# A change to a kernel

A Trainium2 kernel in raw Bass. Each change is traced through the code before it is run; then its result is given, and at the end why.

## The inputs

From the reference program:

~~~python
kernel_name = 'mk_gnn_resnorm_d4_gnn_r32_e3b3e5'
~~~

The reference program's inputs, by name, type and shape:

~~~text
x: float32 [3125, 64]
src: int32 [103125]
dst: int32 [103125]
edge_type_8: int32 [103125]
node_vec1: float32 [3125, 1]
L0_gnn_W1_out: float32 [64, 64]
L0_gnn_W1_back: float32 [64, 64]
L0_gnn_W2_out: float32 [64, 64]
L0_gnn_W2_back: float32 [64, 64]
L1_gnn_W1: float32 [128, 128]
L1_gnn_b1: float32 [128]
L1_gnn_W2: float32 [128, 64]
L1_gnn_b2: float32 [64]
L2_gnn_l1_wq: float32 [64, 128]
L2_gnn_l1_bq: float32 [128]
L2_gnn_l1_wk: float32 [64, 128]
L2_gnn_l1_bk: float32 [128]
L2_gnn_l1_wv: float32 [64, 128]
L2_gnn_l1_bv: float32 [128]
L2_gnn_l1_ws: float32 [64, 64]
L2_gnn_l1_bs: float32 [64]
L2_gnn_l2_wq: float32 [64, 128]
L2_gnn_l2_bq: float32 [128]
L2_gnn_l2_wk: float32 [64, 128]
L2_gnn_l2_bk: float32 [128]
L2_gnn_l2_wv: float32 [64, 128]
L2_gnn_l2_bv: float32 [128]
L2_gnn_l2_ws: float32 [64, 64]
L2_gnn_l2_bs: float32 [64]
L3_gnn_weight: float32 [2, 8, 64, 64]
L3_gnn_root: float32 [2, 64, 64]
L3_gnn_bias: float32 [2, 64]
~~~

## The kernel

This version passes the check below. Parts that the changes do not touch are left out, as marked.

~~~python
import concourse.bass as bass
from concourse import mybir
from concourse.alu_op_type import AluOpType as ALU
from contextlib import ExitStack, contextmanager
import itertools
F32 = mybir.dt.float32
I32 = mybir.dt.int32
I16 = mybir.dt.int16
F16 = mybir.dt.float16
BF16 = mybir.dt.bfloat16
U16 = mybir.dt.uint16
ACT = mybir.ActivationFunctionType
AX = mybir.AxisListType
ds = bass.ds
P = 128
N = 3125
E = 103125
# ... lines 18 to 20 left out
NP = W * P
TAIL = N - (W - 1) * P
T = -(-E // P)
CH = -(-T // P)
NT = CH * P
FULL_T = E // P
LAST_T = E - FULL_T * P
CN = 16
HC = 3 * D + 2
NO_NODE = 4000.0
CUT = 512
# ... lines 32 to 39 left out
NEG = -1e30
_serial = itertools.count()
class Own:
    def __init__(self, eng, sem):
        self.eng, self.sem, self.base, self.n = eng, sem, 0, 0
    def at(self, base):
        self.base, self.n = base, 0
# ... lines 47 to 49 left out
    def wait(self):
        self.eng.wait_ge(self.sem, self.base + self.n)
# ... lines 52 to 54 left out
def wait_alone(eng, sem, value, passed):
    eng.wait_ge(sem, value)
    eng.sem_inc(passed, 1)
# ... lines 58 to 60 left out
    def sem(self, name):
        self.sems.append(self.nc.alloc_semaphore(name))
        return self.sems[-1]
# ... lines 64 to 68 left out
def allocate(nc, ctx):
    k = Kept(nc)
    def sb(name, shape, dt):
        return ctx.enter_context(nc.sbuf_tensor(name, shape, dt))
# ... lines 73 to 76 left out
    k.src_t = sb("src_t", [P, NT], F32)
    k.dst_t = sb("dst_t", [P, NT], F32)
    k.msg_row = sb("msg_row", [P, NT], I32)
    k.typ = sb("typ", [P, NT], F32)
# ... lines 81 to 92 left out
    k.cnt_windows = NP // CN
    k.cnt_fixed = 4
    k.cnt_row = sb("cnt_row", [1, k.cnt_windows, 4], I32)
    k.cnt_spans = nc.dram_tensor("count_spans", [k.cnt_windows, 4], I32).ap()
    k.rounds = nc.dram_tensor("neighbour_rounds", [W, 4], I32).ap()
    k.rounds_row = sb("rounds_row", [1, W, 4], I32)
    k.ways = nc.dram_tensor("neighbour_ways", [1, 4], I32).ap()
    k.at = nc.dram_tensor("count_rows", [W, P, NP], BF16).ap()
    k.a = nc.dram_tensor("count_panels", [W, P, W, P], BF16).ap()
    k.packed = nc.dram_tensor("type_panels", [W, P, W, P], U16).ap()
# ... lines 103 to 108 stand in the diff
    k.agg = sb("agg", [P, W, 2, D], F32)
    k.parts = sb("parts", [P, W, 2, HC], BF16)
def allocate_edges(nc, ctx, k):
    sb = lambda n, s, d: ctx.enter_context(nc.sbuf_tensor(n, s, d))
    k.p = sb("p", [P, W, 2 * D], F32)
def allocate_attention(nc, ctx, k):
    sb = lambda n, s, d: ctx.enter_context(nc.sbuf_tensor(n, s, d))
    k.qt = sb("qt", [P, NP], F32)
    k.kt = sb("kt", [P, NP], F32)
    k.va = sb("va", [P, W, 2 * D], F32)
def allocate_relations(nc, ctx, k):
    sb = lambda n, s, d: ctx.enter_context(nc.sbuf_tensor(n, s, d))
    k.hp = sb("hp", [P, W, NREL, HC], BF16)
def prepare(nc, k, x, src, dst, edge_type, node_vec1):
    with ExitStack() as ctx:
        sb = lambda n, s, d: ctx.enter_context(nc.sbuf_tensor(n, s, d))
        sem = lambda n: k.sem(n)
# ... lines 126 to 128 left out
        rowf = sb("rowf", [P, NT], F32)
        tp = [ctx.enter_context(nc.psum_tensor(f"tp{j}", [P, 2 * CUT], F32)) for j in range(3)]
        blank, loaded, consts, floats, turned, kept = map(
            sem, ("blank", "loaded", "consts", "floats", "turned", "kept"))
        own_v, own_p = map(sem, ("prep_own", "prep_own_p"))
# ... lines 134 to 138 left out
        def _(sp):
# ... lines 140 to 150 left out
            sp.dma_start(k.vec[:, 0:W - 1],
                         node_vec1[0:(W - 1) * P, :].rearrange("(w p) a -> p (w a)", p=P),
                         allow_slow_non_contiguous=True).then_inc(loaded, 16)
            sp.dma_start(k.vec[0:TAIL, W - 1:W], node_vec1[(W - 1) * P:N, :]).then_inc(loaded, 16)
        @block.gpsimd
        def _(pool):
# ... lines 157 to 163 left out
            own.did(pool.memset(k.identb[:, :], 0.0))
            own.did(pool.memset(k.tri[:, :], 1.0))
            own.wait()
            for m in (k.ident, k.identb):
                pool.affine_select(out=m[:, :], in_=m[:, :], compare_op=ALU.not_equal, fill=1.0, base=0,
                                   pattern=[[-1, P]], channel_multiplier=1).then_inc(consts, 1)
            pool.affine_select(out=k.tri[:, :], in_=k.tri[:, :], compare_op=ALU.is_gt, fill=0.0, base=0,
                               pattern=[[1, P]], channel_multiplier=-1).then_inc(consts, 1)
            pool.iota(k.iota_p[:, :], pattern=[[1, P]], base=0, channel_multiplier=0,
# ... lines 173 to 178 stand in the diff
            v.wait_ge(loaded, 16 * 13)
            for j in range(3):
                v.tensor_copy(rawf[j][:, :, :], raw[j][:, :, :]).then_inc(floats, 1)
            v.wait_ge(floats, 2)
            v.tensor_reduce(t_min[:, :], rawf[1][:, :, :], AX.X, ALU.min)
            v.tensor_reduce(t_max[:, :], rawf[1][:, :, :], AX.X, ALU.max)
            for j, out in enumerate((k.src_t, k.dst_t, k.typ)):
                v.wait_ge(turned, j + 1)
                v.tensor_copy(out[:, :], tp[j][:, 0:NT]).then_inc(kept, 1)
            v.wait_ge(kept, 3)
            own.do(v.scalar_tensor_tensor(rowf[:, :], k.typ[:, :], float(NP), k.src_t[:, :], ALU.mult, ALU.add))
# ... lines 190 to 198 left out
def span_tables(nc, k, name, nodes, least, fixed, table, row_out):
    with ExitStack() as ctx:
        sb = lambda n, s, d: ctx.enter_context(nc.sbuf_tensor(f"{name}_{n}", s, d))
        sem = lambda n: k.sem(f"{name}_{n}")
        count = k.cnt_windows // 2
        lo = sb("lo", [count, 2], F32)
        hi = sb("hi", [count, 2], F32)
        hit = sb("hit", [count, 2, NT], F32)
        far = sb("far", [count, 2, NT], F32)
        place = sb("place", [count, NT], F32)
        ones = sb("ones", [count, count], F32)
        bound = sb("bound", [count, 4, 2], F32)
        row = sb("row", [count, 2, 4], I32)
        bc = [ctx.enter_context(nc.psum_tensor(f"{name}_bc{j}", [count, 2 * CUT], F32)) for j in range(2)]
        before_ps = ctx.enter_context(nc.psum_tensor(f"{name}_before", [count, CUT], F32))
        consts, spread, own_v, counted, before, tabled, stored = map(
            sem, ("consts", "spread", "own", "counted", "before", "tabled", "stored"))
        block = ctx.enter_context(nc.Block())
        @block.gpsimd
        def _(pool):
            pool.iota(lo[:, :], pattern=[[count * nodes, 2]], base=0, channel_multiplier=nodes,
                      allow_small_or_imprecise_dtypes=True).then_inc(consts, 1)
            pool.iota(hi[:, :], pattern=[[count * nodes, 2]], base=nodes - 1, channel_multiplier=nodes,
                      allow_small_or_imprecise_dtypes=True).then_inc(consts, 1)
# ... lines 223 to 228 stand in the diff
                for c in range(CH):
                    last = pe.matmul(bc[j][:, c * P:(c + 1) * P], t[:, c:c + 1].broadcast_to([P, count]),
                                     k.ident[:, :], start=True, stop=True, skip_group_check=True)
                last.then_inc(spread, 1)
            pe.wait_ge(counted, 1)
            pe.matmul(before_ps[:, 0:1], k.tri[0:count, 0:count], bound[:, 2, 0:1], start=True, stop=True)
            pe.matmul(before_ps[:, 1:2], ones[:, :], bound[:, 2, 0:1], start=True, stop=False)
            pe.matmul(before_ps[:, 1:2], k.tri[0:count, 0:count], bound[:, 2, 1:2], start=False,
                      stop=True).then_inc(before, 1)
        @block.vector
        def _(v):
            own = Own(v, own_v)
            v.wait_ge(consts, 4)
            v.wait_ge(spread, 2)
            for j in range(2):
                own.did(v.tensor_scalar(far[:, j, :], bc[0][:, 0:NT], lo[:, j:j + 1], None, ALU.is_ge))
            own.wait()
            for j in range(2):
                own.did(v.scalar_tensor_tensor(hit[:, j, :], bc[1][:, 0:NT], hi[:, j:j + 1], far[:, j, :],
                                               ALU.is_le, ALU.mult))
            own.wait()
            for j in range(2):
                own.did(v.scalar_tensor_tensor(far[:, j, :], place[:, :], 1.0, hit[:, j, :], ALU.add, ALU.mult))
            own.wait()
            own.did(v.tensor_reduce(bound[:, 1, :], far[:, :, :], AX.X, ALU.max))
            for j in range(2):
                own.did(v.scalar_tensor_tensor(hit[:, j, :], place[:, :], -float(NT), hit[:, j, :], ALU.add, ALU.mult))
# ... lines 256 to 268 left out
            v.wait_ge(before, 1)
# ... lines 270 to 272 left out
        def _(sp):
            sp.wait_ge(tabled, 1)
            sp.dma_start(table.rearrange("(j p) c -> p j c", j=2), row[:, :, :]).then_inc(stored, 16)
            sp.wait_ge(stored, 16)
            sp.dma_start(row_out[:, :, :], table.rearrange("(a w) c -> a w c", a=1)).then_inc(stored, 16)
            sp.wait_ge(stored, 32)
def load_row(eng, row, bounds):
    regs = [eng.alloc_register(f"row_{next(_serial)}") for _ in bounds]
    eng.load(regs, row)
    out = []
    for reg, (lo, hi) in zip(regs, bounds):
        kept = eng.alloc_register(f"row_{next(_serial)}")
        eng.reg_alu(kept, reg, lo, ALU.max)
        out.append(eng.snap(kept, min_val=lo, max_val=hi))
    return out
def count_edges(nc, k):
    with ExitStack() as ctx:
        sb = lambda n, s, d: ctx.enter_context(nc.sbuf_tensor(f"cnt_{n}", s, d))
        sem = lambda n: k.sem(f"cnt_{n}")
        SETS = 4
        FIX = k.cnt_fixed
        WC = k.cnt_windows
        LO = W * CN
        PER = P // CN
        src_i = sb("src_i", [P, NT], I32)
        dst_i = sb("dst_i", [P, NT], I32)
# ... lines 299 to 329 stand in the diff
            own.did(v.tensor_copy(src_i[:, :], k.src_t[:, :]))
            own.did(v.tensor_copy(dst_i[:, :], k.dst_t[:, :]))
            own.do(v.tensor_scalar(power[:, :], k.typ[:, :], 2.0, 127.0, ALU.mult, ALU.add))
            for out, of, amount, op in ((part[0], src_i, P.bit_length() - 1, ALU.arith_shift_right),
                                        (part[1], src_i, P - 1, ALU.bitwise_and),
                                        (part[2], dst_i, CN.bit_length() - 1, ALU.arith_shift_right),
                                        (part[3], dst_i, CN - 1, ALU.bitwise_and),
                                        (power, power, 23, ALU.arith_shift_left)):
                own.did(v.tensor_scalar(out[:, :], of[:, :], amount, None, op))
            own.wait()
# ... lines 340 to 389 stand in the diff
                for u in range(SETS):
                    first, end, place = following[u % 2]
                    pe.wait_ge(copied, w + u + 1)
# ... lines 393 to 402 stand in the diff
                        fixed(w, u, s)
# ... lines 404 to 419 stand in the diff
                if u == 0:
                    act.wait_ge(stored, m * 32 + 32)
                at = act.snap(m % 2) if not isinstance(w, int) else m % 2
                for c in range(2):
                    last = act.activation(
# ... lines 425 to 441 stand in the diff
                sp.wait_ge(copied, m * PER + (PER + SETS))
                for out, of in zip((k.a, k.packed), panel):
                    sp.dma_start(out[ds(m, 1)].rearrange("m p b n -> p (m b) n"),
                                 of[:, ds(m % 2, 1), :, :].rearrange("p a b n -> p (a b) n")).then_inc(stored, 16)
                wait_alone(sp, stored, m * 32 + 96, passed[1])
def turn_nodes(nc, k, source, func, name):
    with ExitStack() as ctx:
        sem = lambda n: k.sem(n)
        ps = ctx.enter_context(nc.psum_tensor(f"{name}_ps", [D, 7 * CUT], F32))
        turned, copied = sem(f"{name}_turned"), sem(f"{name}_copied")
        block = ctx.enter_context(nc.Block())
        @block.tensor
        def _(pe):
            for s, (c, wd) in enumerate(SLICES):
                for j in range(wd // P):
                    w = c // P + j
                    last = pe.transpose(ps[:, w * P:(w + 1) * P], source[:, w, :], k.ident[:, :])
                last.then_inc(turned, 1)
        @block.scalar
        def _(act):
            for s, (c, wd) in enumerate(SLICES):
                act.wait_ge(turned, s + 1)
                act.activation(k.xt[0:D, c:c + wd], ps[:, c:c + wd], func).then_inc(copied, 1)
# ... lines 465 to 467 left out
def conv_features(nc, k, w_out, w_back, name):
    with ExitStack() as ctx:
        sb = lambda n, s, d: ctx.enter_context(nc.sbuf_tensor(f"{name}_{n}", s, d))
        sem = lambda n: k.sem(f"{name}_{n}")
# ... lines 472 to 476 left out
        scale = sb("scale", [D, 2], F32)
        rest = sb("rest", [P, W * 2 * D], F32)
        ps = ctx.enter_context(nc.psum_tensor(f"{name}_ps", [P, 7 * CUT], F32))
        loaded, own_v, var_ok, std_ok, normed, products, copied = map(
            sem, ("loaded", "own", "var_ok", "std_ok", "normed", "products", "copied"))
# ... lines 482 to 487 left out
        def _(v):
# ... lines 489 to 499 left out
            v.tensor_scalar(k.xt[0:D, :], k.xt[0:D, :], scale[:, 0:1], scale[:, 1:2],
                            ALU.mult, ALU.add).then_inc(normed, 1)
            v.wait_ge(copied, len(SLICES))
# ... lines 503 to 516 left out
        def _(act):
            act.wait_ge(var_ok, 1)
            act.activation(std[:, :], mv[:, 1:2], ACT.Sqrt, bias=eps[:, 0:1]).then_inc(std_ok, 1)
            for s, (c, wd) in enumerate(SLICES):
                act.wait_ge(products, s + 1)
                act.activation(k.y[:, c // P:(c + wd) // P, :, :].rearrange("p w c d -> p (w c d)"),
                               ps[:, c:c + wd], ACT.Copy).then_inc(copied, 1)
# ... lines 524 to 532 left out
def conv_sums(nc, k, first, name):
    with ExitStack() as ctx:
        sb = lambda n, s, d: ctx.enter_context(nc.sbuf_tensor(f"{name}_{n}", s, d))
        sem = lambda n: k.sem(f"{name}_{n}")
# ... lines 537 to 548 left out
        turned, copied, own_v, summed, read, panel_read = map(
            sem, ("turned", "copied", "own", "summed", "read", "panel_read"))
# ... lines 551 to 570 left out
        def _(pe):
# ... lines 572 to 576 left out
            def window(w, u):
                pe.wait_ge(panel_in[u], (w - u) * 8 + 16)
                def turn(g):
                    b, n = GRP[g]
                    pe.wait_ge(copied, w * NG + g + 1)
# ... lines 582 to 593 left out
                if first:
                    pe.wait_ge(copied, (w + 1) * NG + 2)
# ... lines 596 to 605 left out
        def _(act):
            if not first:
                return
            act.sem_inc(copied, 2)
            for u in range(2):
                act.sem_inc(rows_out[u], 16)
            def window(w, u):
                act.wait_ge(rows_out[u], (w - u) * 8 + 16)
                act.wait_ge(summed, w + 1)
                for g, (b, n) in enumerate(GRP):
                    act.wait_ge(turned, w * NG + g + 1)
                    act.activation(rows[u][:, b * P:(b + n) * P], tps[g % 2][:, 0:n * P], ACT.Copy).then_inc(copied, 1)
                act.wait_ge(copied, (w + 1) * NG + 2)
# ... lines 619 to 658 left out
def conv_result(nc, k, name):
    with ExitStack() as ctx:
        sb = lambda n, s, d: ctx.enter_context(nc.sbuf_tensor(f"{name}_{n}", s, d))
        sem = lambda n: k.sem(f"{name}_{n}")
# ... lines 663 to 665 left out
        own_v, deg_ok, root_ok = map(sem, ("own", "deg_ok", "root_ok"))
# ... lines 667 to 684 left out
def add_and_norm(nc, k, scale, name):
    with ExitStack() as ctx:
        sb = lambda n, s, d: ctx.enter_context(nc.sbuf_tensor(f"{name}_{n}", s, d))
        sem = lambda n: k.sem(f"{name}_{n}")
# ... lines 689 to 692 left out
        own_v, var_ok, std_ok = map(sem, ("own", "var_ok", "std_ok"))
# ... lines 694 to 711 left out
        def _(act):
            act.wait_ge(var_ok, 1)
            act.activation(var[:, :], var[:, :], ACT.Sqrt, bias=eps[:, 0:1], scale=1.0 / D).then_inc(std_ok, 1)
def edge_features(nc, k, w1, b1):
    with ExitStack() as ctx:
        sb = lambda n, s, d: ctx.enter_context(nc.sbuf_tensor(f"ef_{n}", s, d))
        sem = lambda n: k.sem(f"ef_{n}")
# ... lines 719 to 729 left out
        row = sb("row", [W, 4], I32)
        ps = [ctx.enter_context(nc.psum_tensor(f"ef_ps{u}", [P, CUT], F32)) for u in range(4)]
        pt = [ctx.enter_context(nc.psum_tensor(f"ef_pt{u}", [W, CUT], F32)) for u in range(3)]
        po = ctx.enter_context(nc.psum_tensor("ef_po", [P, CUT], F32))
        loaded, own_v, wt_ok, most_ok, most_t, products, kept, rounds_ok, before, over_ok, spread, row_ok, stored = map(
            sem, ("loaded", "own", "wt_ok", "most_ok", "most_t", "products", "kept", "rounds_ok", "before",
# ... lines 736 to 740 left out
        def _(sp):
# ... lines 742 to 745 left out
            sp.dma_start(k.rounds[:, :], row[:, :]).then_inc(stored, 16)
            sp.wait_ge(stored, 16)
            sp.dma_start(k.rounds_row[:, :, :], k.rounds.rearrange("(a w) c -> a w c", a=1)).then_inc(stored, 16)
            sp.dma_start(k.ways[:, :], way[:, :]).then_inc(stored, 16)
            sp.wait_ge(kept, len(PAIRS))
            sp.dma_start(k.q.rearrange("(w p) h -> p w h", p=P), qs[:, :, :]).then_inc(stored, 16)
            sp.wait_ge(stored, 64)
        @block.vector
        def _(v):
# ... lines 755 to 782 left out
            v.wait_ge(before, 1)
# ... lines 784 to 793 left out
        def _(pe):
# ... lines 795 to 800 left out
            pe.matmul(pt[2][:, 0:1], k.tri[0:W, 0:W], rounds[:, :], start=True, stop=True).then_inc(before, 1)
# ... lines 802 to 813 left out
        def _(act):
            for n, (w, m) in enumerate(PAIRS):
# ... lines 816 to 818 left out
                act.activation(qs[:, w:w + m, :], both[:, :, 1, :], ACT.Copy).then_inc(kept, 1)
def edge_maxima(nc, k, w2, b2, narrow):
    with ExitStack() as ctx:
        name = "en" if narrow else "ew"
        sb = lambda n, s, d: ctx.enter_context(nc.sbuf_tensor(f"{name}_{n}", s, d))
        sem = lambda n: k.sem(f"{name}_{n}")
        H = 2 * D
        F = 4
        SLOTS = 4
# ... lines 828 to 831 left out
        place = sb("place", [P, NP], I16)
# ... lines 833 to 837 left out
        first = sb("first", [P, W], F32)
        none = sb("none", [P, 8], F32)
        idx = sb("idx", [P, RING, 8], I32)
        now = [sb(f"now{u}", [P, F], I32) for u in range(SLOTS)]
# ... lines 842 to 850 left out
        consts, found, raw_free, own_v, own_x, own_y, arrived, added, taken, now_ok, lined = map(
# ... lines 852 to 857 left out
        passed = [sem(f"passed{e}") for e in range(4)]
        block = ctx.enter_context(nc.Block())
        def once(eng):
            at = 0 if narrow else 1
# ... lines 862 to 864 left out
        def all_rounds(eng):
            rounds, before = window_rounds(eng, W - 1)
# ... lines 867 to 879 left out
        def _(pool):
            with once(pool):
                pool.iota(place[:, :], pattern=[[-1, NP]], base=NP, channel_multiplier=0,
                          allow_small_or_imprecise_dtypes=True).then_inc(consts, 1)
# ... lines 884 to 904 left out
        def _(v):
            with once(v):
# ... lines 907 to 917 left out
                def search(w, piece):
# ... lines 919 to 937 left out
                    for b in blocks:
                        c, wd = BLOCKS[b]
                        row = left[:, c:c + wd]
# ... lines 941 to 952 left out
                def find(w, g):
# ... lines 954 to 956 left out
                    one = first[:, ds(w, 1)]
# ... lines 958 to 1077 left out
        def _(act):
            with once(act):
# ... lines 1080 to 1082 left out
                with act.Fori(0, all_rounds(act), 2) as g:
                    here = act.snap(gathered, min_val=16 * F)
# ... lines 1085 to 1100 left out
def attention_features(nc, k, wq, bq, wk, bk, wv, bv, ws, bs, name):
    with ExitStack() as ctx:
        sb = lambda n, s, d: ctx.enter_context(nc.sbuf_tensor(f"{name}_{n}", s, d))
        sem = lambda n: k.sem(f"{name}_{n}")
# ... lines 1105 to 1113 left out
        row = lambda b: b.rearrange("(a n) -> a n", a=1)
# ... lines 1115 to 1153 left out
def attention(nc, k, name):
    with ExitStack() as ctx:
        sb = lambda n, s, d: ctx.enter_context(nc.sbuf_tensor(f"{name}_{n}", s, d))
        sem = lambda n: k.sem(f"{name}_{n}")
# ... lines 1158 to 1163 left out
        def slot(j):
# ... lines 1165 to 1189 left out
        turned, lined, summed, outed, backed, done, own_v, passed_v, passed_p, passed_e = map(
# ... lines 1191 to 1217 left out
        def _(pool):
            def ready(w, u):
# ... lines 1220 to 1230 left out
        def _(act):
            def mask(w, u):
                act.wait_ge(mask_in[u], (w - u) * 8 + 16)
                act.activation(no_row[u][:, :], no_row[u][:, :], ACT.Relu, bias=huge[:, 0:1],
                               scale=NEG).then_inc(masked, 1)
# ... lines 1236 to 1333 left out
        def _(v):
# ... lines 1335 to 1347 left out
            def find_top(w, u):
# ... lines 1349 to 1352 left out
                wait_alone(v, own_v, own.base + own.n, passed_v)
# ... lines 1354 to 1364 left out
            def finish(w, u, starts):
# ... lines 1366 to 1371 left out
                for h in range(2):
# ... lines 1373 to 1375 left out
                    wait_alone(v, own_v, own.base + own.n, passed_v)
# ... lines 1377 to 1403 left out
def relation_features(nc, k, weight, root, bias, first, name):
    with ExitStack() as ctx:
        sb = lambda n, s, d: ctx.enter_context(nc.sbuf_tensor(f"{name}_{n}", s, d))
        sem = lambda n: k.sem(f"{name}_{n}")
# ... lines 1408 to 1410 left out
        ps = [ctx.enter_context(nc.psum_tensor(f"{name}_ps{u}", [P, CUT], F32)) for u in range(6)]
        rs = [ctx.enter_context(nc.psum_tensor(f"{name}_rs{u}", [P, CUT], F32)) for u in range(2)]
        loaded, blank, products, kept, rooted, own_v, split = map(
            sem, ("loaded", "blank", "products", "kept", "rooted", "own", "split"))
        stored = [sem(f"stored{u}") for u in range(4)]
# ... lines 1416 to 1421 left out
        def _(sp):
            sp.dma_start(wt[0:D, 0:NREL, :], weight.rearrange("r d f -> d r f")).then_inc(loaded, 16)
            sp.dma_start(wt[0:D, NREL, :], root[:, :]).then_inc(loaded, 16)
            sp.dma_start(wt[D:D + 1, NREL, :], bias.rearrange("(a n) -> a n", a=1)).then_inc(loaded, 16)
            table = k.h.rearrange("(r w p) d -> w p r d", r=NREL, p=P)
            for w in range(W):
                sp.wait_ge(kept, w + 1)
                sp.dma_start(table[w], hs[w % 4][:, :, :]).then_inc(stored[w % 4], 16)
            for u in range(4):
                sp.wait_ge(stored[u], 16 * len(range(u, W, 4)))
        @block.vector
        def _(v):
# ... lines 1434 to 1438 left out
            for i in range(W + 2):
                if i < W:
                    v.wait_ge(kept, i + 1)
                    if i >= 4:
                        v.wait_ge(own_v, read[i - 4])
# ... lines 1444 to 1451 left out
                if i >= 2:
                    w = i - 2
                    v.wait_ge(own_v, done[w])
# ... lines 1455 to 1457 left out
        def _(pe):
            pe.wait_ge(loaded, 48)
            pe.wait_ge(blank, 1)
            for w in range(W):
# ... lines 1462 to 1465 left out
                at = k.xt[:, w * P:(w + 1) * P]
                pe.matmul(ps[w % 6][:, :], at, wt[:, 0:NREL, :].rearrange("p r d -> p (r d)"),
                          start=True, stop=True).then_inc(products, 1)
                pe.matmul(rs[w % 2][:, 0:D], at, wt[:, NREL, :], start=True, stop=True).then_inc(rooted, 1)
        @block.scalar
        def _(act):
            for w in range(W):
                act.wait_ge(products, w + 1)
                if w >= 4:
                    act.wait_ge(stored[w % 4], 16 * (w // 4))
                    act.wait_ge(split, w - 3)
                act.activation(hs[w % 4][:, :, :].rearrange("p r d -> p (r d)"), ps[w % 6][:, :], ACT.Copy)
                act.activation(k.hp[:, w, :, 0:D], ps[w % 6][:, :].rearrange("p (r d) -> p r d", r=NREL),
                               ACT.Copy).then_inc(kept, 1)
def relation_sums(nc, k, name):
    with ExitStack() as ctx:
        sb = lambda n, s, d: ctx.enter_context(nc.sbuf_tensor(f"{name}_{n}", s, d))
        sem = lambda n: k.sem(f"{name}_{n}")
# ... lines 1484 to 1491 left out
        ps = [ctx.enter_context(nc.psum_tensor(f"{name}_ps{u}", [P, 4 * CUT], F32)) for u in range(2)]
        packed_in = [sem(f"packed_in{u}") for u in range(2)]
        cut, made_a, made_v, used, freed, own_v = map(
            sem, ("cut", "made_a", "made_v", "used", "freed", "own"))
        passed = [sem(f"passed{e}") for e in range(3)]
# ... lines 1497 to 1502 left out
        def made(eng, w, r, e):
            by, sem_ = (BY_V, made_v) if r in BY_V else (BY_A, made_a)
            wait_alone(eng, sem_, w * len(by) + (by.index(r) + 1), passed[e])
# ... lines 1506 to 1514 left out
        def _(v):
            own = Own(v, own_v)
            def cut_out(w, u, r):
                wait_alone(v, used, w * NREL + (r + 1), passed[0])
                v.tensor_scalar(bits[r][:, :, :], packed[u][:, :, :], 2 * r, 3,
                                ALU.logical_shift_right, ALU.bitwise_and).then_inc(cut, 1)
            def number(w, r):
                wait_alone(v, cut, w * NREL + (r + 1 + 2 * NREL), passed[0])
                v.tensor_copy(count[r], bits[r][:, :, :]).then_inc(made_v, 1)
            def finish(w, u, begun):
                own.at(begun)
                wait_alone(v, used, w * NREL + 2 * NREL, passed[0])
# ... lines 1527 to 1537 left out
            def window(w, u):
                wait_alone(v, packed_in[u], (w - u) * 8 + 16, passed[0])
# ... lines 1540 to 1549 left out
        def _(act):
            def window(w, u):
                for r in BY_A:
                    act.wait_ge(cut, w * NREL + (r + 1 + 2 * NREL))
                    act.activation(count[r], bits[r][:, :, :], ACT.Copy).then_inc(made_a, 1)
            windows(act, window)
        @block.tensor
        def _(pe):
            pe.sem_inc(used, NREL)
            pe.sem_inc(freed, 2)
            def window(w, u):
                wait_alone(pe, freed, w + 1, passed[2])
                for r in range(NREL):
# ... lines 1563 to 1567 left out
                    last.then_inc(used, 1)
            windows(pe, window)
def relation_rest(nc, k, name):
    with ExitStack() as ctx:
        sb = lambda n, s, d: ctx.enter_context(nc.sbuf_tensor(f"{name}_{n}", s, d))
        sem = lambda n: k.sem(f"{name}_{n}")
        rel = sb("rel", [P, NREL], F32)
        row = sb("row", [P, 1], I32)
        got = sb("got", [P, D], F32)
        hot = sb("hot", [P, P], F32)
# ... lines 1578 to 1585 left out
        consts, laid, gathered, eaten, own_v, made, used, opened, closed = map(
            sem, ("consts", "laid", "gathered", "eaten", "own", "made", "used", "opened", "closed"))
        passed = [sem(f"passed{e}") for e in range(3)]
        block = ctx.enter_context(nc.Block())
        PER = P // CN
        def each_window(eng, begin, tile, end):
            windows = eng.value_load(k.ways[0:1, 2:3], min_val=1, max_val=W)
            most = eng.value_load(k.ways[0:1, 3:4], min_val=1, max_val=T + k.cnt_fixed + 1)
            nth, first, stop, cap = (eng.alloc_register(f"{name}_{n}") for n in ("nth", "first", "stop", "cap"))
            eng.reg_mov(nth, 1)
            with eng.Fori(0, windows) as w:
                bounds = ((0, T), (1, T + k.cnt_fixed + 1), (0, 1 << 20), (0, 1)) * PER
                found = load_row(eng, k.cnt_row[:, ds(w * PER, PER), :].rearrange("a w c -> a (w c)"), bounds)
# ... lines 1599 to 1612 left out
        def _(pool):
            pool.iota(rel[:, :], pattern=[[1, NREL]], base=0, channel_multiplier=0,
                      allow_small_or_imprecise_dtypes=True).then_inc(consts, 1)
            pool.sem_inc(eaten, 1)
            def tile(w, t, n):
                wait_alone(pool, eaten, n, passed[0])
                pool.tensor_copy(row[:, :], k.msg_row[:, ds(t, 1)]).then_inc(laid, 1)
                wait_alone(pool, laid, n, passed[0])
                pool.indirect_dma_start(out=got[:, :], out_offset=None, in_=k.h[:, :],
                                        in_offset=bass.IndirectOffsetOnAxis(ap=row[:, 0:1], axis=0)
                                        ).then_inc(gathered, 16)
            each_window(pool, lambda w: None, tile, lambda w: None)
        @block.vector
        def _(v):
            v.memset(zero[:, :], 0.0).then_inc(opened, 1)
            v.wait_ge(consts, 1)
            v.sem_inc(used, 1)
            def tile(w, t, n):
                wait_alone(v, used, n, passed[1])
                v.tensor_scalar(hot[:, :], k.iota_p[:, :], k.wbase[:, ds(w, 1)], k.dst_t[:, ds(t, 1)],
                                ALU.add, ALU.is_equal)
                v.tensor_scalar(kind[:, :], rel[:, :], k.typ[:, ds(t, 1)], None, ALU.is_equal).then_inc(own_v, 1)
                wait_alone(v, own_v, n, passed[1])
                wait_alone(v, gathered, n * 16, passed[1])
                v.tensor_tensor(spread[:, :, :], kind[:, :].unsqueeze(2).broadcast_to([P, NREL, D]),
                                got[:, :].unsqueeze(1).broadcast_to([P, NREL, D]), ALU.mult).then_inc(made, 1)
                wait_alone(v, made, n, passed[1])
                v.sem_inc(eaten, 1)
            def end(w):
# ... lines 1642 to 1655 left out
        def _(pe):
            def begin(w):
                wait_alone(pe, opened, w + 1, passed[2])
                for out in (sums, counts):
                    pe.matmul(out[:, :], zero[:, 0:P], zero[:, :], start=True, stop=True, skip_group_check=True)
            def tile(w, t, n):
                wait_alone(pe, made, n, passed[2])
                pe.matmul(sums[:, :], hot[:, :], spread[:, :, :].rearrange("p r d -> p (r d)"), start=False, stop=True,
                          skip_group_check=True)
                pe.matmul(counts[:, 0:NREL], hot[:, :], kind[:, :], start=False, stop=True,
                          skip_group_check=True).then_inc(used, 1)
            def end(w):
                pe.matmul(counts[:, CUT - NREL:CUT], zero[:, 0:P], zero[:, 0:NREL], start=True, stop=True,
                          skip_group_check=True).then_inc(closed, 1)
            each_window(pe, begin, tile, end)
def store_nodes(nc, k, out):
    with ExitStack() as ctx:
        stored = k.sem("out_stored")
        block = ctx.enter_context(nc.Block())
        @block.sync
        def _(sp):
            sp.dma_start(out[0:(W - 1) * P, :].rearrange("(w p) d -> p w d", p=P),
                         k.x[:, 0:W - 1, :]).then_inc(stored, 16)
            sp.dma_start(out[(W - 1) * P:N, :], k.x[0:TAIL, W - 1, :]).then_inc(stored, 16)
            sp.wait_ge(stored, 32)
def build(nc, x, src, dst, edge_type_8, node_vec1, *rest):
# ... lines 1682 to 1690 stand in the diff
                turn_nodes(nc, k, k.z if n else k.x, ACT.Relu, f"c{n}t")
                conv_features(nc, k, a, b, f"c{n}f")
                conv_sums(nc, k, n == 0, f"c{n}s")
                conv_result(nc, k, f"c{n}r")
            add_and_norm(nc, k, 2.0, "n0")
        k.clear_semaphores()
        with ExitStack() as own:
            allocate_edges(nc, own, k)
            turn_nodes(nc, k, k.x, ACT.Copy, "et")
            edge_features(nc, k, weights[4], weights[5])
# ... lines 1701 to 1704 left out
        with ExitStack() as own:
            allocate_attention(nc, own, k)
            for n in range(2):
                turn_nodes(nc, k, k.z if n else k.x, ACT.Copy, f"a{n}t")
# ... lines 1709 to 1712 left out
        weight, root, bias = weights[24:27]
        with ExitStack() as own:
            allocate_relations(nc, own, k)
            for n in range(2):
                turn_nodes(nc, k, k.z if n else k.x, ACT.Copy, f"r{n}t")
# ... lines 1718 to 1742 left out
~~~

## The check

Each version is built for the chip and then run in the instruction-level simulator with its race detector on. The run must end, and the outputs must be finite and agree with the reference within bounds. A version can fail by a data race, a semaphore race, a deadlock, NaN or inf, wrong values, a read of memory that it has not written, or a refusal by the build. The simulator fills memory that was never written with NaN and refuses most reads of bytes that still belong to an earlier tile.

## Change 1, to the kernel above

~~~diff
--- before.py
+++ after.py
@@ -103,6 +103,8 @@
     k.q = nc.dram_tensor("edge_q", [NP, 2 * D], F32).ap()
     k.h = nc.dram_tensor("rel_h", [NREL * NP, D], F32).ap()
     return k
+def allocate_counts(nc, ctx, k):
+    k.window_keys = ctx.enter_context(nc.sbuf_tensor("window_keys", [P, k.cnt_windows * P], I16))
 def allocate_convolution(nc, ctx, k):
     sb = lambda n, s, d: ctx.enter_context(nc.sbuf_tensor(n, s, d))
     k.y = sb("y", [P, W, 2, D], F32)
@@ -173,6 +175,8 @@
                       allow_small_or_imprecise_dtypes=True).then_inc(consts, 1)
             pool.iota(k.wbase[:, :], pattern=[[P, W]], base=0, channel_multiplier=0,
                       allow_small_or_imprecise_dtypes=True).then_inc(consts, 1)
+            half = k.cnt_windows // 2 * P
+            pool.iota(k.window_keys[:, 0:half], pattern=[[1, half]], base=0, channel_multiplier=0)
         @block.vector
         def _(v):
             own = Own(v, own_v)
@@ -223,6 +227,8 @@
             pool.iota(place[:, :], pattern=[[1, NT]], base=0, channel_multiplier=0,
                       allow_small_or_imprecise_dtypes=True).then_inc(consts, 1)
             pool.memset(ones[:, :], 1.0).then_inc(consts, 1)
+            half = k.cnt_windows // 2 * P
+            pool.iota(k.window_keys[:, half:2 * half], pattern=[[1, half]], base=half, channel_multiplier=0)
         @block.tensor
         def _(pe):
             for j, t in enumerate((k.t_max, k.t_min)):
@@ -299,31 +305,40 @@
         part = [sb(f"part{j}", [P, NT], I32) for j in range(4)]
         power = sb("power", [P, NT], I32)
         iota_l = sb("iota_l", [P, LO], F16)
-        iota_k = sb("iota_k", [P, P], F32)
-        kbase = sb("kbase", [P, WC], F32)
         keys = sb("keys", [P, NT, 3], F32)
-        here = [sb(f"here{u}", [P, P], I16) for u in range(SETS)]
         now = [sb(f"now{u}", [P, FIX, 3], F32) for u in range(SETS)]
-        hot_k = sb("hot_k", [P, 2, FIX, 2, P], BF16)
+        hot_k = sb("hot_k", [P, 2, FIX, P], BF16)
+        hot_w = sb("hot_w", [P, 2, FIX, P], BF16)
         hot_l = sb("hot_l", [P, 2, FIX, LO], BF16)
-        more_k = sb("more_k", [P, 2, 2, P], BF16)
+        more_k = sb("more_k", [P, 2, P], BF16)
+        more_w = sb("more_w", [P, 2, P], BF16)
         more_l = sb("more_l", [P, 2, LO], BF16)
         panel = [sb(f"panel{u}", [P, 2, W, P], dt) for u, dt in enumerate((BF16, U16))]
         ps = [ctx.enter_context(nc.psum_tensor(f"cnt_ps{u}", [P, 2 * CUT], F32)) for u in range(SETS)]
-        iotas, own_v, ready, laid, hots, used, more_hots, more_used, copied, stored = map(
-            sem, ("iotas", "own", "ready", "laid", "hots", "used", "more_hots", "more_used", "copied", "stored"))
-        passed = [sem(f"passed{e}") for e in range(3)]
+        iotas, own_v, ready, laid, hots, weighted, used, more_hots, more_weighted, more_used, copied, stored = map(
+            sem, ("iotas", "own", "ready", "laid", "hots", "weighted", "used", "more_hots", "more_weighted",
+                  "more_used", "copied", "stored"))
+        passed = [sem(f"passed{e}") for e in range(4)]
         block = ctx.enter_context(nc.Block())
         STEPS = FIX // 2
+        one = lambda t, slot: t[:, ds(slot, 1), :].rearrange("p a n -> p (a n)")
         def spans(eng, w):
             bounds = ((0, T), (FIX + 1, T + FIX + 1), (NT - T, NT + WC * (T + FIX + 1)), (0, 1)) * 2
-            found = load_row(eng, k.cnt_row[:, ds(w, 2), :].rearrange("a w c -> a (w c)"), bounds)
+            row = k.cnt_row[:, w:w + 2, :] if isinstance(w, int) else k.cnt_row[:, ds(w, 2), :]
+            found = load_row(eng, row.rearrange("a w c -> a (w c)"), bounds)
             return found[0:3], found[4:7]
         @block.gpsimd
         def _(pool):
-            for t, step in ((iota_l, 1), (iota_k, 1), (kbase, P)):
-                pool.iota(t[:, :], pattern=[[step, t.shape[1]]], base=0, channel_multiplier=0,
-                          allow_small_or_imprecise_dtypes=True).then_inc(iotas, 1)
+            pool.iota(iota_l[:, :], pattern=[[1, LO]], base=0, channel_multiplier=0,
+                      allow_small_or_imprecise_dtypes=True).then_inc(iotas, 1)
+            pool.wait_ge(ready, 1)
+            pool.sem_inc(weighted, SETS * STEPS)
+            with pool.Fori(0, WC - SETS + 1, SETS) as w:
+                for u in range(SETS):
+                    if u % 2 == 0:
+                        found = spans(pool, w + u)
+                    wait_alone(pool, weighted, w * STEPS + (u + 1) * STEPS, passed[3])
+                    pool.tensor_copy(now[u][:, :, :], keys[:, ds(found[u % 2][0], FIX), :]).then_inc(laid, 1)
         @block.vector
         def _(v):
             own = Own(v, own_v)
@@ -340,50 +355,48 @@
             own.did(v.scalar_tensor_tensor(keys[:, :, 0], part[0][:, :], float(CN), part[3][:, :], ALU.mult, ALU.add))
             own.did(v.scalar_tensor_tensor(keys[:, :, 1], part[2][:, :], float(P), part[1][:, :], ALU.mult, ALU.add))
             own.do(v.tensor_copy(keys[:, :, 2], power[:, :].bitcast(F32)))
-            v.wait_ge(iotas, 3)
+            v.wait_ge(iotas, 1)
             v.sem_inc(ready, 1)
             v.sem_inc(more_used, NT + FIX + 1)
-            def tile(k2, lows, u, low_at, key_at, power_at):
-                v.tensor_scalar(k2[0], here[u][:, :], key_at, None, ALU.is_equal)
-                v.tensor_scalar(k2[1], here[u][:, :], key_at, power_at, ALU.is_equal, ALU.mult)
+            def tile(hot, lows, here, low_at, key_at):
+                v.tensor_scalar(hot, here, key_at, None, ALU.is_equal)
                 return v.tensor_scalar(lows, iota_l[:, :], low_at, None, ALU.is_equal)
-            def fixed(w, u, s):
+            def fixed(w, u, s, here):
                 v.wait_ge(used, w * STEPS + (u * STEPS + s + 1))
                 for j in (2 * s, 2 * s + 1):
-                    last = tile([hot_k[:, u % 2, j, c, :] for c in range(2)], hot_l[:, u % 2, j, :], u,
-                                *(now[u][:, j, c:c + 1] for c in range(3)))
+                    last = tile(hot_k[:, u % 2, j, :], hot_l[:, u % 2, j, :], here,
+                                *(now[u][:, j, c:c + 1] for c in range(2)))
                 last.then_inc(hots, 1)
             with v.Fori(0, WC - SETS + 1, SETS) as w:
                 following = spans(v, w)
                 for u in range(SETS):
                     first, end, place = following[u % 2]
+                    here = k.window_keys[:, ds(v.snap((w + u) * P), P)]
                     v.wait_ge(laid, w + u + 1)
-                    fixed(w, u, 0)
+                    fixed(w, u, 0, here)
                     with v.Fori(first + FIX, end) as t:
                         at = v.snap(t + place)
                         v.wait_ge(more_used, at)
                         slot = v.snap(at % 2)
-                        tile([more_k[:, ds(slot, 1), c, :].rearrange("p a n -> p (a n)") for c in range(2)],
-                             more_l[:, ds(slot, 1), :].rearrange("p a n -> p (a n)"), u,
-                             *(keys[:, ds(t, 1), c] for c in range(3))).then_inc(more_hots, 1)
+                        tile(one(more_k, slot), one(more_l, slot), here,
+                             *(keys[:, ds(t, 1), c] for c in range(2))).then_inc(more_hots, 1)
                     if u == 1:
                         following = spans(v, w + 2)
                     for s in range(1, STEPS):
-                        fixed(w, u, s)
+                        fixed(w, u, s, here)
         @block.tensor
         def _(pe):
             pe.sem_inc(used, 2 * STEPS)
-            pe.sem_inc(more_hots, NT + FIX)
             pe.wait_ge(ready, 1)
-            def tile(u, k2, lows, fresh):
-                for c in range(2):
-                    last = pe.matmul(ps[u][:, c * CUT:c * CUT + LO], k2[c], lows, start=fresh, stop=True,
+            def tile(u, hot, hot_with, lows, fresh):
+                for c, keys_ in enumerate((hot, hot_with)):
+                    last = pe.matmul(ps[u][:, c * CUT:c * CUT + LO], keys_, lows, start=fresh, stop=True,
                                      skip_group_check=True)
                 return last
             def fixed(w, u, s):
-                pe.wait_ge(hots, w * STEPS + (u * STEPS + s + 1))
+                pe.wait_ge(weighted, w * STEPS + ((u + SETS) * STEPS + s + 1))
                 for j in (2 * s, 2 * s + 1):
-                    last = tile(u, [hot_k[:, u % 2, j, c, :] for c in range(2)], hot_l[:, u % 2, j, :], j == 0)
+                    last = tile(u, hot_k[:, u % 2, j, :], hot_w[:, u % 2, j, :], hot_l[:, u % 2, j, :], j == 0)
                 last.then_inc(used, 1)
             with pe.Fori(0, WC - SETS + 1, SETS) as w:
                 following = spans(pe, w)
@@ -393,10 +406,9 @@
                     fixed(w, u, 0)
                     with pe.Fori(first + FIX, end) as t:
                         at = pe.snap(t + place)
-                        wait_alone(pe, more_hots, at + 1, passed[0])
+                        wait_alone(pe, more_weighted, at + 1, passed[0])
                         slot = pe.snap(at % 2)
-                        tile(u, [more_k[:, ds(slot, 1), c, :].rearrange("p a n -> p (a n)") for c in range(2)],
-                             more_l[:, ds(slot, 1), :].rearrange("p a n -> p (a n)"), False).then_inc(more_used, 1)
+                        tile(u, one(more_k, slot), one(more_w, slot), one(more_l, slot), False).then_inc(more_used, 1)
                     if u == 1:
                         following = spans(pe, w + 2)
                     for s in range(1, STEPS):
@@ -404,16 +416,16 @@
         @block.scalar
         def _(act):
             act.sem_inc(copied, SETS)
+            act.sem_inc(stored, 64)
+            act.sem_inc(more_hots, NT + FIX)
+            act.sem_inc(more_weighted, NT + FIX)
             act.wait_ge(ready, 1)
-            def lay_two(w, u):
-                row = k.cnt_row[:, w + u:w + u + 2, :] if isinstance(w, int) else k.cnt_row[:, ds(w + u, 2), :]
-                bounds = ((0, T), (0, T + FIX + 1), (0, NT + WC * (T + FIX + 1)), (0, 1)) * 2
-                found = load_row(act, row.rearrange("a w c -> a (w c)"), bounds)
-                for j in range(2):
-                    set_ = (u + j) % SETS
-                    act.activation(now[set_][:, :, :], keys[:, ds(found[4 * j], FIX), :], ACT.Copy)
-                    act.activation(here[set_][:, :], iota_k[:, :], ACT.Identity,
-                                   bias=kbase[:, ds(w + (u + j), 1)]).then_inc(laid, 1)
+            def fixed(w, u, s):
+                act.wait_ge(hots, w * STEPS + (u * STEPS + s + 1))
+                for j in (2 * s, 2 * s + 1):
+                    last = act.activation(hot_w[:, u % 2, j, :], hot_k[:, u % 2, j, :], ACT.Copy,
+                                          scale=now[u % SETS][:, j, 2:3])
+                last.then_inc(weighted, 1)
             def keep(w, u):
                 act.wait_ge(used, w * STEPS + (u + 3) * STEPS)
                 m = act.snap(w // PER) if not isinstance(w, int) else w // PER
@@ -425,17 +437,27 @@
                         panel[c][:, ds(at, 1), :, u * CN:(u + 1) * CN].rearrange("p a b n -> p (a b) n"),
                         ps[u % SETS][:, c * CUT:c * CUT + LO].rearrange("p (b n) -> p b n", n=CN), ACT.Copy)
                 last.then_inc(copied, 1)
-            act.sem_inc(stored, 64)
-            lay_two(0, 0)
-            with act.Fori(0, WC - 2 * PER + 1, PER) as w:
+            def eight(w, before):
+                following = spans(act, w)
                 for u in range(PER):
-                    keep(w, u)
-                    if u % 2 == 0:
-                        lay_two(w, u + 2)
-            for u in range(PER):
-                keep(WC - PER, u)
-                if u % 2 == 0 and u + 2 < PER:
-                    lay_two(WC - PER, u + 2)
+                    first, end, place = following[u % 2]
+                    fixed(w, u, 0)
+                    if u or before is not None:
+                        keep(w if u else before, u - 1 if u else PER - 1)
+                    with act.Fori(first + FIX, end) as t:
+                        at = act.snap(t + place)
+                        act.wait_ge(more_hots, at + 1)
+                        slot = act.snap(at % 2)
+                        act.activation(one(more_w, slot), one(more_k, slot), ACT.Copy,
+                                       scale=keys[:, ds(t, 1), 2]).then_inc(more_weighted, 1)
+                    if u % 2 == 1 and u + 1 < PER:
+                        following = spans(act, w + (u + 1))
+                    for s in range(1, STEPS):
+                        fixed(w, u, s)
+            eight(0, None)
+            with act.Fori(PER, WC - PER + 1, PER) as w:
+                eight(w, act.snap(w - PER))
+            keep(WC - PER, PER - 1)
         @block.sync
         def _(sp):
             with sp.Fori(0, W) as m:
@@ -1682,9 +1704,11 @@
     weights, out = rest[:-1], rest[-1]
     with ExitStack() as ctx:
         k = allocate(nc, ctx)
-        prepare(nc, k, x, src, dst, edge_type_8, node_vec1)
-        span_tables(nc, k, "cnt_spans", CN, k.cnt_fixed + 1, k.cnt_fixed, k.cnt_spans, k.cnt_row)
-        count_edges(nc, k)
+        with ExitStack() as own:
+            allocate_counts(nc, own, k)
+            prepare(nc, k, x, src, dst, edge_type_8, node_vec1)
+            span_tables(nc, k, "cnt_spans", CN, k.cnt_fixed + 1, k.cnt_fixed, k.cnt_spans, k.cnt_row)
+            count_edges(nc, k)
         with ExitStack() as own:
             allocate_convolution(nc, own, k)
             for n, (a, b) in enumerate((weights[0:2], weights[2:4])):
~~~

### Trace

1. Hunks in order.
- `allocate_counts`: new SBUF `window_keys` [P, 200*128] I16.
- `prepare`: pool iota fills columns 0 to 12799.
- `span_tables`: pool iota fills columns 12800 to 25599.
- `count_edges` buffers: `iota_k`, `kbase`, `here` go. `hot_k` and `more_k` shrink; `hot_w`, `more_w`, semaphores `weighted`, `more_weighted` and `passed[3]` appear.
- Pool: lays `now` instead of scalar.
- Vector: makes only the one-hot, reading `window_keys`.
- Tensor: waits on `weighted` and `more_weighted`.
- Scalar: makes `hot_w` and `more_w`; `keep` moves into `eight`.
- `build`: a new stack around the first three phases.

2. Constants. TAIL and NP imply W = 25, NP = 3200; T = 806, CH = 7, NT = 896; WC = 200, PER = 8, LO = 400, STEPS = 2, SETS = 4, FIX = 4. Largest key is 25599, which fits I16. `window_keys` costs 51200 bytes per partition. In `count_edges` the printed buffers sum to about 72 KiB. The persistent ones are partly left out, so no full total can be formed; 50 + 72 KiB leaves about 86 KiB of 208 for them.

3. Who orders the two unsignalled iotas? `pool.iota(k.window_keys[:, 0:half], ...)` has no increment, nor has the second. The next signalled pool instruction after both is `pool.iota(iota_l...).then_inc(iotas, 1)`, and the vector does `v.wait_ge(iotas, 1)` before its first read of `here`. The Trainium skill says each Q7 core takes its share of instruction N+1 only after finishing its share of N, and completion needs all eight cores. So `iotas` at 1 implies both halves are written. Columns: 0 to 12799 and 12800 to 25599, no gap. The reader's last slice is (196+3)*128 = 25472 to 25599, inside.

4. Is the iota legal? Both omit `allow_small_or_imprecise_dtypes=True`, while the I16 `place` in `edge_maxima` passes it. Output is integer, and every value is exact in I16. The name speaks of small or imprecise types; whether the builder counts 16 bits as small is not shown, and the Trainium skill does not say. This remains an open risk for a build refusal, not a finding.

5. Same values? Old `here` was iota_k + kbase[w+u] = (w+u)*128 + i; the new slice holds the same, still I16. Old second operand was is_equal times power; now scalar gives Copy with `scale=now[..][:, j, 2:3]`, 0 or 1 times a power of two, exact in BF16. Scale is a [P,1] fp32 SBUF operand, which the Trainium skill lists as an ACTIVATE operand. In the overflow, `keys[:, ds(t, 1), 2]` is also [P,1].

6. `now` reuse. Pool for window n waits `weighted` >= 2(n+1), after `pool.sem_inc(weighted, 8)`. n=0..3: 2 to 8, met by the credit. n=4: 10, so scalar finished both steps of window 0; scalar had waited `hots`, so the vector had read `now[0]` too. n=199: 400 = 8 + 392, window 195 done. The vector waits `laid` >= n+1, one increment per window. The pool reads `keys` after `ready`, which follows `own.do`'s wait. Reuse is closed by `wait_alone(pool, weighted, ...)`.

7. Could scalar's increments of `weighted` arrive before the pool's 8 and let a waiter through wrongly? Scalar's first needs `hots`, which needs `laid`, which the pool gives after its credit. PE for n=0, s=0 waits 0 + 4*2 + 0 + 1 = 9 = 8 + 1. Window 199, s=1: 392 + 14 + 2 = 408 = 8 + 400. Exact.

8. `hot_k`, `hot_l`, `hot_w` double slots. Vector for window n, step s waits `used` >= 2n+s+1 with credit 4: PE has done window n-2 step s. PE's wait on `weighted` followed scalar's read of `hot_k`, so overwriting `hot_k` is safe against both readers. Scalar writes `hot_w` after `hots` >= 2n+s+1, incremented only after that same `used` wait, so PE is done with the old `hot_w`. PE reads `hot_l` through the chain `hots` to `weighted`. For n=0: used 1 and 2 come from the credit 4; n=2, s=0: 5 = 4 + 1.

9. Overflow. With at starting at NT+FIX = 900: vector waits `more_used` >= 900, credit 901; at=901 passes; at=902 needs PE's 900 done. Scalar waits `more_hots` >= 901 = 900 credit + 1; PE waits `more_weighted` >= 901 = 900 + 1. The credit for `more_hots` now comes from scalar itself, ahead of scalar's own wait, so the wait always counts it, even if the vector's increment lands earlier. Writing `more_w` at 902 follows `more_hots`, which follows `more_used` 902, hence PE's read of slot 0. Slots alternate by at % 2 on all three. Scalar's trip bounds come from the same `spans` row as vector and PE, with `following[u % 2]`.

10. Scalar's loop order. `eight(0, None)`: u=0 `fixed(0,0)` with no keep; u=1 keep(0,0); up to u=7 keep(0,6). Fori w = 8, 16, ..., 192: u=0 gives keep(w-8, 7); u=1 keep(w,0). After: keep(192, 7). Every window 0 to 199 is kept once, in order. Spans rows: w, w+2, w+4, w+6; the last reads 198 and 199. In u=7 nothing is fetched.

11. Keep semaphores. keep of n waits `used` >= 2(n+3) = 4 + 2(n+1): all PE steps of n. At m=2, u=0 `stored` >= 96 = 64 + 32, the first panel's two stores. Sync waits `copied` >= 8m+12 = 4 + 8(m+1). The last, m=24: 204 = 4 + 200. PE waits `copied` >= n+1, meaning window n-4 kept, so a PSUM set is not overwritten and its banks are not touched by two engines.

12. Is there a cycle? keep(n-1) stands after scalar's `fixed(n, 0)`. That needs `hots` of window n step 0: vector needs PE through n-2 step 0 and its own window n-1, whose overflow needs PE and scalar's overflow of n-1, which scalar issued earlier. PE for window n-1 needs `copied` from keep(n-5), issued long before. keep(n-1) itself needs only scalar's `fixed(n-1, 1)`, already issued. The pool needs window n-4 weighted. Sync's store of panel m needs keep(8m+7), issued at u=0 of the next eight; the keep that waits for it is for m+2. No cycle appears.

13. Register use: scalar calls `spans` eight times (four unrolled, four in the loop), against eight `lay_two` calls before, so scalar's named registers do not grow; sixteen inner loops are added. How registers are reclaimed is not printed. Removed names `iota_k`, `kbase`, `here` have no printed reader left. `passed[3]` exists as the range became 4.

14. After the phase, `window_keys` is released and convolution buffers may take its bytes. The last reader is the vector's tile for window 199, signalled by `hots`, then `weighted`, `used`, `copied`, and `stored`, which sync awaits at m*32 + 96 = 864 = 64 + 800.

15. Weighing. No data race, semaphore race or cycle follows from the printed lines. The riskiest new access is the vector's read of `window_keys`, closed by `v.wait_ge(iotas, 1)` after `iota_l` on the same pool queue. What remains is a possible build refusal, of the I16 iota without its flag or over space. The forecast is that it passes.

Verdict before the run: it passes the check (chance of passing: 75 in 100).

### Result

The version passed the check. It also gave the right result on a Trainium2 chip.

## Why change 1 passed

A near version failed with a data race:

~~~text
RaceCondition: Single-core race (core 0)
WRITE(cnt_now0) without proper synchronization with prior op READ(cnt_now0) which is Activation instruction #1, but this WRITE is only synchronized with Activation instructions through #0.
Prior Instruction I-1010 : ACT Activation wait:S[cnt_hots]>=9 out=[dt.bfloat16@cnt_hot_w_set:[[1024, 128], [1, 128]]] in=[dt.bfloat16@cnt_hot_k_set:[[1024, 128], [1, 128]], 0, dt.float32@cnt_now0_set+2:[[12, 128], [1, 1]], 0] func=ActivationFunctionType.Copy 
Current Instruction I-285 :  PL TensorCopy out=[dt.float32@cnt_now0_set:[[12, 128], [1, 12]]] in=[dt.float32@cnt_keys_set:R[Pool_tmp_290][[2688, 128], [1, 12]]]  update:S[cnt_laid]++1
~~~

From that version to this one:

~~~diff
--- before.py
+++ after.py
@@ -333,10 +333,10 @@
                       allow_small_or_imprecise_dtypes=True).then_inc(iotas, 1)
             pool.wait_ge(ready, 1)
-            pool.sem_inc(hots, SETS * STEPS)
+            pool.sem_inc(weighted, SETS * STEPS)
             with pool.Fori(0, WC - SETS + 1, SETS) as w:
                 for u in range(SETS):
                     if u % 2 == 0:
                         found = spans(pool, w + u)
-                    wait_alone(pool, hots, w * STEPS + (u + 1) * STEPS, passed[3])
+                    wait_alone(pool, weighted, w * STEPS + (u + 1) * STEPS, passed[3])
                     pool.tensor_copy(now[u][:, :, :], keys[:, ds(found[u % 2][0], FIX), :]).then_inc(laid, 1)
         @block.vector
@@ -395,5 +395,5 @@
                 return last
             def fixed(w, u, s):
-                pe.wait_ge(weighted, w * STEPS + (u * STEPS + s + 1))
+                pe.wait_ge(weighted, w * STEPS + ((u + SETS) * STEPS + s + 1))
                 for j in (2 * s, 2 * s + 1):
                     last = tile(u, hot_k[:, u % 2, j, :], hot_w[:, u % 2, j, :], hot_l[:, u % 2, j, :], j == 0)
@@ -422,5 +422,5 @@
             act.wait_ge(ready, 1)
             def fixed(w, u, s):
-                act.wait_ge(hots, w * STEPS + ((u + SETS) * STEPS + s + 1))
+                act.wait_ge(hots, w * STEPS + (u * STEPS + s + 1))
                 for j in (2 * s, 2 * s + 1):
                     last = act.activation(hot_w[:, u % 2, j, :], hot_k[:, u % 2, j, :], ACT.Copy,
~~~

The place most easily broken is the reuse of `now[u]`. Pool overwrites a slot that has two readers: vector takes columns 0 and 1, scalar takes column 2 through `scale=now[u % SETS][:, j, 2:3]`. Vector reads first and raises `hots`; scalar waits on `hots`, reads, and then raises `weighted`. Of these two semaphores, only `weighted` covers both readers.

The keeping line is `wait_alone(pool, weighted, w * STEPS + (u + 1) * STEPS, passed[3])`. At w=4, u=0 it asks for 10, the credit 8 plus both scalar steps of window 0.

The near version waited for the same 10 on `hots`, which says only that vector had made window 0. The message names the missing order: the Pool copy I-285 writes `cnt_now0` against the read by Activation I-1010, whose wait is `S[cnt_hots]>=9`, that version's first wait (0 + 4*2 + 0 + 1). Likely this is Pool's trip w=4; the message does not give the trip.

The near version's credit sat on `hots`. Moving it to `weighted` lowers scalar's first wait to 1 and raises PE's to 9, so both counts still match. The deciding rule, from the code and the message: a buffer may be rewritten only once the writer is ordered after all its readers, here by the wait on `weighted`, which the last reader raises.

The trace in hindsight. The forecast was right. Step 6 decided it: it takes the wait to 10 on `weighted` and covers both readers of `now[0]`, the very order the near version lacked. Step 15 nevertheless ranks `window_keys` as riskiest.

Two steps hold false words. Step 2, "sum to about 72 KiB": the printed buffers give 75552 bytes, 73.8 KiB, leaving about 84 KiB. Step 12, "needs only scalar's `fixed(n-1, 1)`": `keep` also waits for PE's `used` and, at u=0, for `stored`; no cycle follows.

The result settles step 4's doubt over the I16 iota without its flag, step 2's partly unseen space total, and step 13's unprinted register reclaiming: the build accepted all three.

To carry over. When a change inserts a stage on another engine that also reads a shared ring buffer, check that the writer's reuse waits together cover every reader, as here one wait does on a semaphore raised by the last reader, and that the starting credit and every wait on such a semaphore move together.
